# A change to a kernel

A Trainium2 kernel in raw Bass. Each change is traced through the code before it is run; then its result is given, and at the end why.

## The inputs

From the reference program:

~~~python
kernel_name = 'mk_seq_postln_d1_jaxref_r4_5de41b'
~~~

The reference program's inputs, by name, type and shape:

~~~text
L0_attn_embedded: float32 [8, 512, 256]
L0_attn_Wq: float32 [256, 256]
L0_attn_bq: float32 [256]
L0_attn_Wk: float32 [256, 256]
L0_attn_bk: float32 [256]
L0_attn_Wv: float32 [256, 256]
L0_attn_bv: float32 [256]
L0_attn_gamma: float32 [256]
L0_attn_beta: float32 [256]
L0_ffn_w1_w: float32 [1024, 256]
L0_ffn_w1_s: float32 [1024]
L0_ffn_w2_w: float32 [1024, 256]
L0_ffn_w2_s: float32 [1024]
L0_ffn_h1_w: float32 [1024, 1024]
L0_ffn_h1_s: float32 [1024]
L0_ffn_h2_w: float32 [1024, 1024]
L0_ffn_h2_s: float32 [1024]
L0_ffn_w3_w: float32 [256, 1024]
L0_ffn_w3_s: float32 [256]
~~~

## The kernel

This version passes the check below. Parts that the changes do not touch are left out, as marked.

~~~python
from contextlib import ExitStack
import concourse.bass as bass
from concourse import mybir
F32 = mybir.dt.float32
F32R = mybir.dt.float32r
I32 = mybir.dt.int32
U16 = mybir.dt.uint16
BF16 = mybir.dt.bfloat16
ALU = mybir.AluOpType
ACT = mybir.ActivationFunctionType
AX = mybir.AxisListType
P = 128
B, S, D = 8, 512, 256
H, HD = 16, 16
DH = 1024
QT = S // P
DT = D // P
HT = DH // P
QUAD = 4
NQUAD = H // QUAD
SPLIT = 4 * HD
ROWS = SPLIT + 2
VW = HD + 1
# ... lines 24 to 30 stand in the diff
WARM_UP = 9
SCALE = 1.0 / float(S) ** 0.5
HUGE = 1e30
STEPS = NQUAD * QT
RING = 4
LAG = 2
X_AT = (6, 8, 12, 13)
N_TILE = 9
N12 = QT * N_TILE
# ... lines 40 to 48 stand in the diff
                  w3T, s3, ident, out):
    base = (nc.sbuf_base + 63) // 64 * 64
    top = [base]
    def place(name, shape, dt, at=None):
# ... lines 53 to 59 left out
    def both(name, shape, at=None):
        rounded = place(name, shape, F32R, at)
        return rounded, rounded[:].bitcast(F32)
    def weights(name, tiles, width):
        at = top[0]
# ... lines 65 to 74 left out
    A = top[0]
# ... lines 76 to 81 left out
    QKlo, QKlo_f = both("qk_lo", [P, 2 * DT, S], A + 8 * KB)
    QKf = place("qk_full", [P, 2 * DT, S], F32, A + 16 * KB)
    QKhi, QKhi_f = both("qk_hi", [P, 2 * DT, S], A + 24 * KB)
# ... lines 85 to 87 left out
    hidC_lo, hidC_lof = both("hidC_lo", [P, HT, S])
    X2hi, X2hif = both("x2T_hi", [P, DT, S], C)
    X2lo, X2lof = both("x2T_lo", [P, DT, S], C + 4 * KB)
    SIL = place("gate", [P, 2, S], F32, C + 8 * KB)
    PT = place("probsT", [P, RING, QUAD, S], F32, C)
# ... lines 93 to 99 stand in the diff
    VXT = place("v_ones", [P, QT * VX + HD], F32)
    X = place("x_tok", [P, QT, D], F32)
    Vm = place("v_negative", [P, QT, D], F32, top[0])
    T1 = place("scaled_y", [P, QT, D], F32, top[0])
    OUT = place("out_tok", [P, QT, D], F32)
    GAM = place("gamma_b", [P, D], F32)
    BET = place("beta_b", [P, D], F32)
    BV = place("bv_b", [P, D], F32)
    S3 = place("s3_b", [P, D], F32)
    ID = place("ident_sb", [P, P], F32)
# ... lines 110 to 113 left out
    SC = place("scales", [P, 4, HT], F32)
    NEGM = place("neg_max", [P, 2, P], F32)
# ... lines 116 to 127 left out
    LOST1 = place("lost_row", [P, 1], F32)
    ONESF = place("ones_f", [P, 1], F32)
    FLAG = place("inexact", [1, 1], I32)
# ... lines 131 to 136 stand in the diff
        def sem(name):
            return ctx.enter_context(nc.semaphore(name))
# ... lines 139 to 150 stand in the diff
        qk_proj, v_proj = sem("qk_proj"), sem("v_proj")
        qk_biased = sem("qk_biased")
        qk_split = sem("qk_split")
        squared, squares_summed = sem("squared"), sem("squares_summed")
        range_known = sem("range_known")
        v_taken, v_step, v_ready = sem("v_taken"), sem("v_step"), sem("v_ready")
        scored = sem("scored")
        maxed = sem("maxed")
        max_turned = sem("max_turned")
        max_hi_done, max_split = sem("max_hi_done"), sem("max_split")
        scoredT = sem("scoredT")
        exp_done = sem("exp_done")
        probs_ready = sem("probs_ready")
        diag_ready = sem("diag_ready")
        pv_done = sem("pv_done")
        zT_taken = sem("zT_taken")
        rec_done, z_taken = sem("rec_done"), sem("z_taken")
        rstd_done, rstd_last_done = sem("rstd_done"), sem("rstd_last_done")
        norm_step, last_step = sem("norm_step"), sem("last_step")
        beta_added = sem("beta_added")
        x2_ready, x2_turned = sem("x2_ready"), sem("x2_turned")
        x2_hi_done, x2_split = sem("x2_hi_done"), sem("x2_split")
        ffn1, ffn23 = sem("ffn1"), sem("ffn23")
        gate_done, up_done, gelu_done = sem("gate_done"), sem("up_done"), sem("gelu_done")
        hi_done, lo_done = sem("hi_done"), sem("lo_done")
        y_done, y_taken, out_ready = sem("y_done"), sem("y_taken"), sem("out_ready")
        chunk_used = sem("chunk_used")
        block = ctx.enter_context(nc.Block())
        def per_batch(body):
            for b in range(B):
                body(b, b == 0, b == B - 1)
        def after(engine, s, b, n, count):
# ... lines 183 to 198 stand in the diff
                return 2 + which
            return 4 + (2 * m + 2 + which) % 4
        def bank23(m):
# ... lines 202 to 216 stand in the diff
            return PM[:, s % 2, :, :]
        CHUNKS = 2 * HT + 2 * 2 * HT + QT * 4
        def x2_part(part):
            if part == 0:
                return PS[:, 4:4 + DT, 0:X2_CUT], slice(0, X2_CUT)
            return PS[:, 0, 0:DT * P].rearrange("p (c s) -> p c s", c=DT), slice(X2_CUT, S)
        PIECES = [(src, w, raw, i, PIECE // w.shape[2])
                  for src, w, raw in ((w1T, W1, W1raw), (w2T, W2, W2raw), (h1T, G1, G1raw), (h2T, G2, G2raw),
                                      (w3T, W3, W3raw))
# ... lines 226 to 279 stand in the diff
            def store_rows(b):
# ... lines 281 to 312 stand in the diff
                head_group(1)
                c0 = 0
                for m in range(HT):
# ... lines 316 to 318 left out
                for layer, w in ((2, h1T), (3, h2T)):
                    for m in range(HT):
                        if (layer, m) == (2, 4):
                            head_group(2)
                        if (layer, m) == (3, 0):
                            head_group(3)
                        chunks(b, c0, 2, hidden(w, m))
                        c0 += 2
                if not last:
                    start_attention(b + 1)
# ... lines 329 to 344 stand in the diff
                    sp.dma_start(XT[:], xT[(b + 1) * D:(b + 2) * D, :].rearrange("(t p) s -> p t s", p=P)).then_inc(xT_in, 16)
# ... lines 346 to 358 stand in the diff
                if True:
                    sp.dma_start(out[(b - 1) * S:b * S, :].rearrange("(t p) d -> p t d", p=P), OUT[:]).then_inc(out_stored, 16)
                load_stacks(b, 3, True)
                if not last:
                    store_rows(b + 1)
# ... lines 364 to 370 left out
            sp.wait_ge(flag_set, 1)
            inexact = sp.value_load(FLAG[0:1, 0:1], min_val=0, max_val=1)
            with sp.If(inexact):
                from_first_feed_forward(True)
            with sp.Else():
                from_first_feed_forward(False)
            for t in range(QT):
# ... lines 378 to 384 stand in the diff
            nc.gpsimd.memset(MASK[:], 1.0).then_inc(masks_set, 1)
            nc.gpsimd.memset(ONE[:], 0.0).then_inc(masks_set, 1)
            pool.wait_ge(masks_set, 2)
# ... lines 388 to 393 stand in the diff
            def masks(b, s, bounded):
                kt = s % QT
# ... lines 396 to 406 left out
            def split_qk(b, parts):
                for n in parts:
                    after(pool, qk_biased, b, 2 * DT, n + 1)
                    nc.gpsimd.tensor_tensor(QKlo[:, n, :], QKf[:, n, :], QKhi_f[:, n, :],
                                            ALU.subtract).then_inc(qk_split, 1)
# ... lines 412 to 422 left out
            def attention(b, first, bounded):
                if bounded:
                    nc.gpsimd.memset(GRANT[:, 0:1], 0.0).then_inc(probs_ready, STEPS)
                for s in range(STEPS):
                    masks(b, s, bounded)
                    if first and s in ROUND_AT:
                        round_piece(BEFORE + ROUND_AT.index(s))
                    if s == 1 and not first:
                        rstd_last(b - 1)
                    if s in X_AT:
                        t = X_AT.index(s)
                        after(pool, x_in, b, 16, 16)
                        nc.gpsimd.tensor_tensor(XB[:, t, :], X[:, t, :], BET[:], ALU.add).then_inc(beta_added, 1)
                    t, norm = divmod(s - (QT + LAG), QT)
                    if t >= 0 and norm < 2:
                        rstd(b, t, norm)
            def body(b, first, last):
# ... lines 440 to 460 left out
                if last:
                    for t in range(QT):
# ... lines 463 to 468 stand in the diff
            pool.wait_ge(consts_in, 16 * N_CONSTS)
            pool.wait_ge(consts_set, 5)
            per_batch(body)
        @block.scalar
        def _(act):
            def take_x2_hi(b, part):
                after(act, x2_turned, b, 2, part + 1)
                src, dst = x2_part(part)
                nc.scalar.activation(X2hi[:, :, dst], src, ACT.Identity).then_inc(x2_hi_done, 1)
            def bias_qk(b, parts):
                for n in parts:
# ... lines 480 to 482 left out
                    nc.scalar.activation(QKhi[:, n, :], PS[:, bank_qk(n), :], ACT.Identity,
                                         bias=BQK[:, n:n + 1]).then_inc(qk_biased, 1)
# ... lines 485 to 488 left out
            def load_pair(n):
                src, w, raw, i, kts = PIECES[2 * n]
                act.dma_start(raw[:, i:i + 2, :].rearrange("p a (k m) -> p (a k) m", k=kts),
                              src.rearrange("(k p) m -> p k m", p=P)[:, i * kts:(i + 2) * kts, :]).then_inc(
# ... lines 493 to 501 left out
            def body(b, first, last):
# ... lines 503 to 519 left out
                for m in range(HT):
# ... lines 521 to 523 left out
                    nc.scalar.activation(SIL[:, m % 2, :], PS[:, bank1(m, 0, last), :], ACT.Silu,
                                         scale=SC[:, 0, m:m + 1]).then_inc(gate_done, 1)
                    if m < 2 * DT and not last:
                        square_qk(b + 1, m)
                for layer, full in ((2, hidC_full), (3, hidA_full)):
                    for m in range(HT):
                        after(act, ffn23, b, 2 * HT, (layer - 2) * HT + m + 1)
                        nc.scalar.activation(full[:, m, :], PS[:, bank23(m), :], ACT.Gelu,
                                             scale=SC[:, layer, m:m + 1]).then_inc(gelu_done, 1)
                if not last:
                    nc.scalar.activation(TABLE[:, 1:2], ONESF[:], ACT.Exp)
            act.wait_ge(consts_set, 1)
            nc.scalar.activation(TABLE[:, 0:1], ONESF[:], ACT.Identity)
            act.dma_start(WQ[:], wqT.rearrange("(t p) m -> p t m", p=P)).then_inc(q_w_in, 16)
            act.dma_start(BQK[:], bqk).then_inc(bqk_in, 16)
            for n in range(EARLY):
# ... lines 540 to 556 stand in the diff
            nc.vector.memset(ONESF[:], 1.0).then_inc(consts_set, 1)
            nc.vector.memset(ST_f[SPLIT:ROWS, :, 1, :, :], 1.0).then_inc(consts_set, 1)
            nc.vector.memset(VXT[:], 1.0).then_inc(consts_set, 1)
            nc.vector.memset(NEGM[:], 0.0).then_inc(consts_set, 1)
            nc.vector.memset(HALF[:], -0.5).then_inc(consts_set, 1)
            def take_v(b):
                after(dve, v_proj, b, QT, QT)
                after(dve, pv_done, b, STEPS, 0)
                nc.vector.tensor_tensor(
# ... lines 566 to 568 left out
                    ALU.add).then_inc(v_taken, 1)
            def v_rows():
                return VXT[:, 0:QT * VX].rearrange("p (r e) -> p r e", e=VW)[:, :, 0:HD]
            def guard_v(b, part):
                v, negative = v_rows(), Vm[:].rearrange("p t (h e) -> p (t h) e", e=HD)
                if part == 0:
                    after(dve, v_taken, b, 1, 1)
                    after(dve, out_stored, b, 16, -16)
                    nc.vector.tensor_scalar(negative, v, 0.0, None, ALU.min).then_inc(v_step, 1)
                else:
# ... lines 579 to 615 stand in the diff
                after(dve, zT_taken, b, NQUAD, g + 1)
                nc.vector.reciprocal(REC[:].rearrange("p (c e) -> p c e", e=1), ZB[:, :, HD:HD + 1]).then_inc(rec_done, 1)
                after(dve, rec_done, b, NQUAD, g + 1)
# ... lines 619 to 625 left out
            def first_norm(b, t, split_first=False):
# ... lines 627 to 630 left out
                nc.vector.tensor_tensor(Z[:, t, :], Z[:, t, :], X[:, t, :], ALU.add).then_inc(norm_step, 1)
# ... lines 632 to 656 left out
            def split_x2(b, part):
                after(dve, x2_hi_done, b, 2, part + 1)
                src, dst = x2_part(part)
# ... lines 660 to 707 left out
            def attention(b, first, last):
                if not first:
                    last_norm(b)
                for g in range(NQUAD):
                    if first and g == 2:
                        dve.wait_ge(lost_summed, len(PIECES))
                        nc.vector.tensor_reduce(LOST1[:], LOST[:, 0:len(PIECES)], AX.X, ALU.add).then_inc(lost_row_summed, 1)
                    if first and g == 3:
                        dve.wait_ge(lost_all_summed, 1)
                        nc.vector.tensor_scalar(FLAG[:], PS[0:1, 7, 0:1], 0.0, None, ALU.not_equal).then_inc(flag_set, 1)
                    take_z(b, g)
                    first_norm(b, g, last and g == NQUAD - 1)
                    second_norm(b, g)
            def body(b, first, last):
# ... lines 722 to 727 left out
                for m in range(HT):
                    after(dve, gate_done, b, HT, m + 1)
                    after(dve, ffn1, b, 2 * HT, 2 * m + 2)
                    if m == 0 and not last:
# ... lines 732 to 738 stand in the diff
                    after(dve, up_done, b, HT, m + 1)
                    nc.vector.tensor_copy(hidA_hi[:, m, :], hidA_full[:, m, :]).then_inc(hi_done, 1)
                    if not last and m in GUARD_AT:
                        guard_v(b + 1, GUARD_AT[m])
                for layer, full, hi in ((2, hidC_full, hidC_hi), (3, hidA_full, hidA_hi)):
# ... lines 744 to 772 stand in the diff
            def project_half(b, n, k):
                if n == 0 and k == 0:
# ... lines 775 to 779 left out
                ins = nc.tensor.matmul(PS[:, bank_qk(n), :], w[:, k, c * P:(c + 1) * P], XT[:, k, :],
                                       start=(k == 0), stop=(k == DT - 1))
                if k == DT - 1:
                    ins.then_inc(qk_proj, 1)
# ... lines 784 to 787 left out
            def project_v(b, tiles):
                if b == 0:
                    pe.wait_ge(v_w_in, 16)
                for t in tiles:
                    for k in range(DT):
                        ins = nc.tensor.matmul(PS[:, 2 + t // 2, t % 2 * D:(t % 2 + 1) * D],
# ... lines 794 to 842 stand in the diff
                    after_stack(pe, b, g, True)
                for pair in range(2):
# ... lines 845 to 852 stand in the diff
                    ins.then_inc(scoredT, 1)
            def values(b, s):
                g, kt = divmod(s, QT)
                bank = 4 + g % 2
# ... lines 857 to 863 left out
                lo, hi = kt * P, (kt + 1) * P
# ... lines 865 to 874 left out
                for j in range(QUAD):
                    h = g * QUAD + j
                    ins = nc.tensor.matmul(PS[32 * j:32 * j + HD, bank, lo:hi], VXT[:, kt * VX + VW * h:kt * VX + VW * h + HD],
                                           masked(s)[:, j, :], start=False, stop=(kt == QT - 1),
                                           skip_group_check=True)
                ins.then_inc(pv_done, 1)
            def turn_x2(b, part, last):
# ... lines 882 to 885 left out
                bank, tokens = x2_part(part)
                for t in range(tokens.start // P, tokens.stop // P):
                    after(pe, x2_ready, b, QT, t + 1)
                    for c in range(DT):
                        at = t * P - tokens.start
                        ins = nc.tensor.transpose(bank[:, c, at:at + P], X[:, t, c * P:(c + 1) * P], ID[:])
                ins.then_inc(x2_turned, 1)
            def feed_forward(b, last, general):
                chunk = [0]
# ... lines 895 to 904 stand in the diff
                            meanwhile(k)
                        if when is not None:
# ... lines 907 to 911 left out
                        for part in (0, 1):
# ... lines 913 to 918 left out
                            ins = nc.tensor.matmul(out, d if swapped else w, w if swapped else d,
                                                   start=(k == 0 and part == 0), stop=(k == kts - 1 and part == 1))
                        if general and k % per_chunk == per_chunk - 1 and k < kts - 1:
                            ins.then_inc(chunk_used, 1)
                    ins.then_inc(signal, 1)
# ... lines 924 to 956 left out
            pe.wait_ge(masks_set, 4)
            for _ in range(WARM_UP):
                nc.tensor.matmul(PS[:, 5, 0:P], MASK[:], MASK[:], start=True, stop=True)
            pe.wait_ge(q_w_in, 16)
            project(0, range(DT))
            pe.wait_ge(k_w_in, 16)
# ... lines 963 to 1001 stand in the diff
                    after(pe, qk_biased, b, 2 * DT, 2 * DT + 2)
                tokens = (slice(0, X2_CUT), slice(X2_CUT, S))[part]
                for which, w in ((0, W1), (1, W2)):
                    for k in range(DT):
                        for d in (X2hi, X2lo):
                            ins = nc.tensor.matmul(PS[:, bank1(m, which, last), tokens], w[:, k, m * P:(m + 1) * P],
                                                   d[:, k, tokens], start=(k == 0 and d is X2hi),
                                                   stop=(k == DT - 1 and d is X2lo), skip_group_check=True)
                    if part == 1:
                        ins.then_inc(ffn1, 1)
# ... lines 1012 to 1031 left out
            def from_first_feed_forward(general):
                def body(b, first, last):
                    if not first:
                        attention(b)
# ... lines 1036 to 1044 stand in the diff
            with pe.Else():
                from_first_feed_forward(False)
_INS = {
    "x": (B * S, D), "xT": (B * D, S), "wqT": (D, D), "wkT": (D, D), "wvT": (D, D), "bqk": (P, 2 * DT),
# ... lines 1049 to 1085 left out
~~~

## The check

Each version is built for the chip and then run in the instruction-level simulator with its race detector on. The run must end, and the outputs must be finite and agree with the reference within bounds. A version can fail by a data race, a semaphore race, a deadlock, NaN or inf, wrong values, a read of memory that it has not written, or a refusal by the build. The simulator fills memory that was never written with NaN and refuses most reads of bytes that still belong to an earlier tile.

## Change 1, to the kernel above

~~~diff
--- before.py
+++ after.py
@@ -24,7 +24,7 @@
 VX = H * VW
 EPS = 1e-5
 PIECE = 1024
-EARLY = 3
+EARLY = 2
 AHEAD = 3
 TEST_AT = (1, 3, 5, 7)
 ROUND_AT = (3, 5, 7, 9)
@@ -40,9 +40,11 @@
 N_LAST = 3 * QT + 1
 MAXES = H * QT // 2
 SAFE_SQUARES = 1e34
-FIRST_UNITS = H
-SPANS = ((0, 3), (3, 6), (6, 8))
-UNITS = NQUAD * len(SPANS)
+ROW_ORDER = (2, 3, 0, 1)
+UNITS = H * QT // 2
+GROUP_UNITS = UNITS // NQUAD
+HALF_UNITS = UNITS // 2
+SLOTS = UNITS + 2
 X2_CUT = 3 * P
 KB = 1024
 def build_program(nc, x, xT, wqT, wkT, wvT, bqk, bv, gamma, beta, w1T, w2T, h1T, h2T, scales,
@@ -93,7 +95,6 @@
     SQ = place("qk_squares", [P, 2 * DT, S], F32, C + 24 * KB)
     JUNK = place("low_halves", [P, 2, PIECE], BF16, C + 16 * KB)
     JUNK_LATE = place("low_halves_late", [P, 2, PIECE], BF16, A + 8 * KB)
-    RST, RST_f = both("first_stacks", [P, 2, QUAD, S], A + 8 * KB)
     XT = place("xT_sb", [P, DT, S], F32)
     ZB = place("z_blocks", [P, HD, 2 * HD], F32)
     ST, ST_f = both("stacks", [P, 2, 2, QUAD, S])
@@ -131,6 +132,7 @@
     UNBOUNDED = place("scores_unbounded", [1, 1], I32)
     assert top[0] <= nc.sbuf_usable_end, top[0] - nc.sbuf_usable_end
     qk_rows = nc.dram_tensor("qk_rows", [2, NQUAD, 2, HD, 2, 2 * S], F32, kind="Internal").ap()
+    zero_rows = nc.dram_tensor("zero_rows_d", [2, QUAD * S], F32, kind="Internal").ap()
     max_rows = nc.dram_tensor("max_rows_d", [2, H * QT * P], F32, kind="Internal").ap()
     with ExitStack() as ctx:
         PS = ctx.enter_context(nc.psum_tensor("PS", [P, 8, 512], F32))
@@ -139,12 +141,12 @@
         consts_in, q_w_in, k_w_in = sem("consts_in"), sem("q_w_in"), sem("k_w_in")
         v_w_in, bqk_in = sem("v_w_in"), sem("bqk_in")
         pair_in = [sem(f"pair_in{n}") for n in range(11)]
-        first_rows_in = [sem("first_rows_in2"), sem("first_rows_in3")]
         xT_in, x_in = sem("xT_in"), sem("x_in")
         stack_in = [sem("stack_in0"), sem("stack_in1")]
         chunk_in = [sem("chunk_in0"), sem("chunk_in1")]
-        rows_stored, max_stored, out_stored = sem("rows_stored"), sem("max_stored"), sem("out_stored")
-        consts_set, masks_set = sem("consts_set"), sem("masks_set")
+        q_stored, k_stored, zeros_stored = sem("q_stored"), sem("k_stored"), sem("zeros_stored")
+        max_stored, out_stored = sem("max_stored"), sem("out_stored")
+        consts_set, masks_set, zeros_set = sem("consts_set"), sem("masks_set"), sem("zeros_set")
         w_rounded, lost_summed = sem("w_rounded"), sem("lost_summed")
         lost_row_summed, lost_all_summed = sem("lost_row_summed"), sem("lost_all_summed")
         flag_set = sem("flag_set")
@@ -183,16 +185,30 @@
             value = n * b + count
             if value > 0:
                 engine.wait_ge(s, value)
-        LOADS_S, LOADS_T = 6 * 16, 7 * 16
-        IN_PER_BATCH = 2 * LOADS_S + 2 * LOADS_T
+        LOADS, ZEROS, MAX = 6 * 16, 16, 16
         def after_stack(engine, b, group, transposed):
-            loads_s = LOADS_S if b == 0 else 2 * LOADS_S
-            had = (loads_s + (group // 2) * LOADS_T + LOADS_T) if transposed else (group // 2 + 1) * LOADS_S
-            after(engine, stack_in[group % 2], b, IN_PER_BATCH, had if b == 0 else had - LOADS_S)
+            buf = group % 2
+            batch = ZEROS + 2 * LOADS + 2 * MAX + LOADS
+            had = b * batch - (ZEROS if b else 0)
+            zeros = ZEROS if b else 0
+            first = ROW_ORDER.index(group) < 2
+            if not transposed:
+                had += zeros + LOADS if first else zeros + 2 * LOADS
+            else:
+                had += zeros + 2 * LOADS + (2 * MAX + LOADS if first else MAX)
+            engine.wait_ge(stack_in[buf], had)
         def step(layer, m, k):
             return ((layer - 2) * HT + m) * HT + k
-        UNIT_AT = {4 + 8 * u + 6 * (u // (UNITS // 2)): u for u in range(UNITS)}
-        TURN_AT = {54: 0, 108: 1}
+        SLOT_AT = {4 + 3 * slot: slot for slot in range(SLOTS)}
+        def unit_of(slot):
+            part, i = divmod(slot, HALF_UNITS + 1)
+            return None if i == HALF_UNITS else part * HALF_UNITS + i
+        def part_of(slot):
+            return slot // (HALF_UNITS + 1)
+        def half_of(part):
+            return 1 - part
+        def slot_bank(b, slot):
+            return ((0, 2, 4) if b else (4, 6, 0))[slot % 3]
         GUARD_AT = {2: 0, 5: 1}
         def bank1(m, which, last=False):
             if last and m == 2:
@@ -202,15 +218,10 @@
             return 6 + m % 2
         def bank_y(t):
             return 4 + (t + 2) % 4
-        def units_of(b):
-            return UNITS if b else FIRST_UNITS
-        def after_units(engine, s, b, count, per_unit=1):
-            done = FIRST_UNITS + (b - 1) * UNITS if b else 0
-            if per_unit * done + count > 0:
-                engine.wait_ge(s, per_unit * done + count)
+        def after_units(engine, s, b, count):
+            after(engine, s, b, UNITS, count)
         def bank_qk(n):
             return (6, 7, 0, 1)[n]
-        START_BANKS = (0, 4)
         def masked(s):
             if s == 0:
                 return PT[:, RING - 1, 0, :].rearrange("p (j q) -> p j q", j=QUAD)
@@ -226,54 +237,42 @@
                   for i in range(raw.shape[1])]
         BEFORE = len(PIECES) - len(TEST_AT)
         N_CONSTS = 6
+        def load_q(engine, group, r2):
+            engine.dma_start(ST_f[r2:SPLIT:2, group % 2, 0, :, :].rearrange("m (side pair) s -> m side (pair s)", pair=2),
+                             qk_rows[0, group].rearrange("side d part e -> (d part) side e")).then_inc(
+                                 stack_in[group % 2], 16)
+        def load_k(engine, group, r1, r2):
+            engine.dma_start(ST_f[2 * r1 + r2:SPLIT:4, group % 2, 1, :, :].rearrange("d (side pair) s -> d side (pair s)", pair=2),
+                             qk_rows[1, group, :, :, r2, :].rearrange("side d e -> d side e")).then_inc(
+                                 stack_in[group % 2], 16)
         @block.sync
         def _(sp):
             sp.dma_start(XT[:], xT[0:D, :].rearrange("(t p) s -> p t s", p=P)).then_inc(xT_in, 16)
             sp.dma_start(WK[:], wkT.rearrange("(t p) m -> p t m", p=P)).then_inc(k_w_in, 16)
             sp.dma_start(WV[:], wvT.rearrange("(t p) m -> p t m", p=P)).then_inc(v_w_in, 16)
-            sp.dma_start(SC[:], scales.rearrange("p (n t) -> p n t", n=4)).then_inc(consts_in, 16)
-            sp.dma_start(BV[:], bv.rearrange("(a d) -> a d", a=1).to_broadcast([P, D])).then_inc(consts_in, 16)
-            sp.dma_start(ID[:], ident).then_inc(consts_in, 16)
-            for t, src in ((GAM, gamma), (BET, beta), (S3, s3)):
-                sp.dma_start(t[:], src.rearrange("(a d) -> a d", a=1).to_broadcast([P, D])).then_inc(consts_in, 16)
-            def load_rows(stack, group, landed):
+            def load_stacks(b, group, transposed):
+                first = ROW_ORDER.index(group) < 2
+                if transposed:
+                    after(sp, scoredT, b, 2 * STEPS, 2 * QUAD * (group - 1))
+                elif first:
+                    after(sp, scoredT, b, 2 * STEPS, 2 * QUAD * (group + 1) - 2 * STEPS)
+                    after(sp, q_stored, b, 2 * 16, 2 * 16)
+                    after(sp, k_stored, b, 2 * 16, 2 * 16)
+                    if b:
+                        sp.wait_ge(zeros_stored, 16)
+                        sp.dma_start(ST_f[SPLIT:ROWS, group % 2, 0, :, :],
+                                     zero_rows.rearrange("r (h s) -> r h s", h=QUAD)).then_inc(stack_in[group % 2], 16)
+                else:
+                    after_units(sp, scored, b, (ROW_ORDER.index(group) - 1) * GROUP_UNITS)
+                for r2 in range(2):
+                    load_q(sp, group, r2)
                 for r1 in range(2):
-                    sp.dma_start(stack(slice(r1, P, 2))[:, 0:2, :].rearrange("m pair s -> m (pair s)"),
-                                 qk_rows[0, group].rearrange("side d part e -> (side d part) e")).then_inc(landed, 16)
                     for r2 in range(2):
-                        sp.dma_start(stack(slice(2 * r1 + r2, P, 4))[:, 2:4, :].rearrange("m pair s -> m (pair s)"),
-                                     qk_rows[1, group, :, :, r2, :].rearrange("side d e -> (side d) e")).then_inc(landed, 16)
-            def load_stacks(b, group, transposed):
-                n, back = 2 * H, 2 * QUAD * (group - 1)
-                if group >= 2:
-                    if transposed:
-                        after(sp, scoredT, b, n, back)
-                    else:
-                        after_units(sp, scored, b, (group - 1) * units_of(b) // NQUAD)
-                elif transposed:
-                    after_units(sp, scored, b, (group + 3 if b else group + 1) * units_of(b) // NQUAD)
-                else:
-                    after(sp, scoredT, b, n, back)
-                if group == 0 and not transposed:
-                    after(sp, rows_stored, b, 4 * 16, 4 * 16)
-                if not transposed:
-                    load_rows(lambda rows: ST_f[rows, group % 2, 0, :, :], group, stack_in[group % 2])
-                else:
-                    for r2 in range(2):
-                        sp.dma_start(ST_f[r2:SPLIT:2, group % 2, 0, :, :].rearrange("m (side pair) s -> m side (pair s)", pair=2),
-                                     qk_rows[0, group].rearrange("side d part e -> (d part) side e")).then_inc(
-                                         stack_in[group % 2], 16)
-                    for r1 in range(2):
-                        for r2 in range(2):
-                            sp.dma_start(ST_f[2 * r1 + r2:SPLIT:4, group % 2, 1, :, :].rearrange(
-                                "d (side pair) s -> d side (pair s)", pair=2),
-                                         qk_rows[1, group, :, :, r2, :].rearrange("side d e -> d side e")).then_inc(
-                                             stack_in[group % 2], 16)
-                    if b:
-                        load_max(b, group)
+                        load_k(sp, group, r1, r2)
+                if transposed:
+                    load_max(b, group)
             def load_max(b, group):
-                    if group % 2 == 0:
-                        after(sp, max_stored, b, 32, 16 * (group // 2 + 1))
+                    after(sp, max_stored, b, 32, 16 if half_of(0) == group // 2 else 32)
                     sp.dma_start(ST_f[SPLIT:ROWS, group % 2, 0, :, :],
                                  max_rows[:, group * QUAD * S:(group + 1) * QUAD * S].rearrange(
                                      "r (h s) -> r h s", h=QUAD)).then_inc(stack_in[group % 2], 16)
@@ -281,32 +280,36 @@
                 for part, values, done in ((0, QKhi_f, qk_biased), (1, QKlo_f, qk_split)):
                     for a in range(2):
                         after(sp, done, b, 2 * DT, (a + 1) * DT)
-                        sp.dma_start(qk_rows[a].rearrange("g side d part (pair s) -> part (g side d) pair s", pair=2)[part],
-                                     values[:, a * DT:(a + 1) * DT, :]).then_inc(rows_stored, 16)
+                        store_part(a, part, values)
+            def store_part(a, part, values):
+                sp.dma_start(qk_rows[a].rearrange("g side d part (pair s) -> part (g side d) pair s", pair=2)[part],
+                             values[:, a * DT:(a + 1) * DT, :]).then_inc((q_stored, k_stored)[a], 16)
             def chunks(b, first, count, source):
                 for c in range(first, first + count):
                     after(sp, chunk_used, b, CHUNKS, c - 1)
                     src, shape = source(c - first)
                     sp.dma_start(WB[:, c % 2, 0:shape[0] * shape[1]].rearrange("p (k m) -> p k m", m=shape[1]),
                                  src).then_inc(chunk_in[c % 2], 16)
-            def store_max(b, half):
-                after(sp, max_split, b, 2, half + 1)
+            def store_max(b, part):
+                half = half_of(part)
+                after(sp, max_split, b, 2, part + 1)
                 sp.dma_start(max_rows[:, half * MAXES * P:(half + 1) * MAXES * P].rearrange("r (q p) -> q r p", p=P),
                              MROW_f[:, half, :, :]).then_inc(max_stored, 16)
             def start_attention(b):
                 store_max(b, 0)
-                load_stacks(b, 0, True)
                 store_max(b, 1)
+                load_max(b, 0)
+                load_max(b, 1)
             def feed_forward(b, last, general):
                 def hidden(src, m):
                     return lambda c: (src.rearrange("(k p) m -> p k m", p=P)[:, 4 * c:4 * c + 4, m * P:(m + 1) * P], (4, P))
-                def head_group(g):
+                def head_group(i):
                     if not last:
-                        load_stacks(b + 1, g, False)
+                        load_stacks(b + 1, ROW_ORDER[i], False)
                 if not general:
                     if not last:
-                        for g in range(NQUAD):
-                            load_stacks(b + 1, g, False)
+                        for i in range(NQUAD):
+                            head_group(i)
                         start_attention(b + 1)
                     return
                 head_group(0)
@@ -329,16 +332,19 @@
                 for t in range(QT):
                     chunks(b, c0, 4, lambda c: (w3T.rearrange("(k p) m -> p k m", p=P)[:, 2 * c:2 * c + 2, :], (2, D)))
                     c0 += 4
-            store_rows(0)
-            for g in range(2):
-                load_stacks(0, g, False)
-            for g in range(2, NQUAD):
-                load_rows(lambda rows: RST_f[rows, g - 2, :, :], g, first_rows_in[g - 2])
-            load_stacks(0, 0, True)
-            load_stacks(0, 1, True)
-            store_max(0, 0)
-            load_max(0, 0)
-            load_max(0, 1)
+            sp.wait_ge(zeros_set, 1)
+            sp.dma_start(zero_rows.rearrange("r (h s) -> r h s", h=QUAD), ST_f[SPLIT:ROWS, 0, 0, :, :]).then_inc(zeros_stored, 16)
+            for a in range(2):
+                sp.wait_ge(qk_biased, (a + 1) * DT)
+                store_part(a, 0, QKhi_f)
+                sp.wait_ge(qk_split, (a + 1) * DT)
+                store_part(a, 1, QKlo_f)
+            sp.wait_ge(k_stored, 2 * 16)
+            for r2 in range(2):
+                load_k(sp, ROW_ORDER[0], 0, r2)
+            for group in ROW_ORDER[1:]:
+                load_stacks(0, group, False)
+            start_attention(0)
             def attention(b, first, last):
                 if not last:
                     after(sp, v_proj, b, QT, QT)
@@ -346,13 +352,9 @@
                 if first:
                     sp.dma_start(X[:], x[b * S:(b + 1) * S, :].rearrange("(t p) d -> p t d", p=P)).then_inc(x_in, 16)
                     load_stacks(b, 2, True)
-                    store_max(b, 1)
-                    load_max(b, 2)
                     load_stacks(b, 3, True)
-                    load_max(b, 3)
                     store_rows(b + 1)
                     return
-                load_stacks(b, 1, True)
                 load_stacks(b, 2, True)
                 after(sp, out_ready, b, QT, 0)
                 sp.dma_start(X[:], x[b * S:(b + 1) * S, :].rearrange("(t p) d -> p t d", p=P)).then_inc(x_in, 16)
@@ -378,7 +380,8 @@
                 sp.wait_ge(out_ready, QT * (B - 1) + t + 1)
                 sp.dma_start(out[(B - 1) * S + t * P:(B - 1) * S + (t + 1) * P, :], OUT[:, t, :]).then_inc(out_stored, 16)
             sp.wait_ge(out_stored, 16 * (B - 1 + QT))
-            sp.wait_ge(rows_stored, 4 * 16 * B)
+            sp.wait_ge(q_stored, 2 * 16 * B)
+            sp.wait_ge(k_stored, 2 * 16 * B)
             sp.wait_ge(max_stored, 2 * 16 * B)
         @block.gpsimd
         def _(pool):
@@ -388,6 +391,8 @@
             nc.gpsimd.affine_select(out=MASK[:], in_=MASK[:], compare_op=ALU.is_ge, fill=0.0, base=0,
                                     pattern=[[-1, P]], channel_multiplier=1).then_inc(masks_set, 1)
             nc.gpsimd.memset(ONE[:, HD:HD + 1], 1.0).then_inc(masks_set, 1)
+            pool.wait_ge(masks_set, 4)
+            nc.gpsimd.memset(ST_f[SPLIT:ROWS, :, 0, :, :], 0.0).then_inc(zeros_set, 1)
             def low_part(n_before, b, full, hi, lo, m):
                 after(pool, hi_done, b, 3 * HT, n_before + m + 1)
                 nc.gpsimd.tensor_tensor(lo[:, m, :], full[:, m, :], hi[:, m, :], ALU.subtract).then_inc(lo_done, 1)
@@ -463,6 +468,7 @@
                         after(pool, last_step, b, N_LAST, 4 * t + 4)
                         nc.gpsimd.tensor_tensor(NY[:, t:t + 1], VE[:, t:t + 1], HALF[:, t:t + 1],
                                                 ALU.pow).then_inc(rstd_last_done, 1)
+            pool.wait_ge(zeros_set, 1)
             split_qk(0, range(2 * DT))
             for n in range(BEFORE):
                 round_piece(n)
@@ -540,17 +546,28 @@
                 load_pair(n)
             act.wait_ge(bqk_in, 16)
             bias_qk(0, range(2 * DT))
+            act.wait_ge(zeros_set, 1)
+            act.wait_ge(q_stored, 2 * 16)
+            for r2 in range(2):
+                load_q(act, ROW_ORDER[0], r2)
             for n in range(2 * DT):
                 square_qk(0, n)
-            act.wait_ge(consts_in, 16 * N_CONSTS)
+            act.wait_ge(k_stored, 2 * 16)
+            for r2 in range(2):
+                load_k(act, ROW_ORDER[0], 1, r2)
+            act.dma_start(ID[:], ident).then_inc(consts_in, 16)
+            act.dma_start(SC[:], scales.rearrange("p (n t) -> p n t", n=4)).then_inc(consts_in, 16)
+            for t, src in ((BV, bv), (GAM, gamma), (BET, beta), (S3, s3)):
+                act.dma_start(t[:], src.rearrange("(a d) -> a d", a=1).to_broadcast([P, D])).then_inc(consts_in, 16)
             for n in range(BEFORE):
                 sum_lost(n)
                 if n == 2 * EARLY - 1:
-                    act.wait_ge(stack_in[0], LOADS_S)
+                    act.wait_ge(stack_in[ROW_ORDER[0] % 2], LOADS)
                     for pair in range(EARLY, EARLY + AHEAD):
                         load_pair(pair)
                 elif n % 2 and n >= 2 * EARLY and n // 2 + AHEAD < len(PIECES) // 2:
                     load_pair(n // 2 + AHEAD)
+            act.wait_ge(consts_in, 16 * N_CONSTS)
             per_batch(body)
         @block.vector
         def _(dve):
@@ -579,37 +596,33 @@
                     after(dve, v_step, b, 1, 1)
                     nc.vector.scalar_tensor_tensor(out=v, in0=v, scalar=0.0, in1=negative,
                                                    op0=ALU.max, op1=ALU.add).then_inc(v_ready, 1)
-            def row_max(b, unit, bank=0, sides=range(2)):
+            def row_max(b, slot):
+                unit, bank = unit_of(slot), slot_bank(b, slot)
                 after_units(dve, scored, b, unit + 1)
-                if b:
-                    group, span = divmod(unit, len(SPANS))
-                    lo, hi = SPANS[span]
-                    for side in range(2):
-                        at = (group % 2 * 2 + side) * 2 * QT
-                        nc.vector.tensor_reduce(NEGM[:, group // 2, at + lo:at + hi],
-                                                PS[:, 3 * side:3 * side + hi - lo, :], AX.X, ALU.max,
-                                                negate=True).then_inc(maxed, 1)
-                    return
-                i, half = divmod(unit, 2)
-                for side in sides:
-                    h = i // 2 * QUAD + i % 2 + 2 * side
-                    at = h % (H // 2) * QT + 2 * half
-                    nc.vector.tensor_reduce(NEGM[:, h // (H // 2), at:at + 2],
-                                            PS[:, bank + 2 * side:bank + 2 * side + 2, :], AX.X, ALU.max,
-                                            negate=True).then_inc(maxed, 1)
+                group, (j, pair) = ROW_ORDER[unit // GROUP_UNITS], divmod(unit % GROUP_UNITS, 2)
+                at = (group % 2 * QUAD + j) * QT + 2 * pair
+                nc.vector.tensor_reduce(NEGM[:, group // 2, at:at + 2], PS[:, bank:bank + 2, :], AX.X, ALU.max,
+                                        negate=True).then_inc(maxed, 1)
             def sum_squares(b):
                 after(dve, squared, b, 2 * DT, 2 * DT)
                 nc.vector.tensor_reduce(QSUM1[:], QSUM[:], AX.X, ALU.add).then_inc(squares_summed, 1)
-            def split_max(b, half, bank=0):
-                after(dve, max_turned, b, 2, half + 1)
+            def split_max(b, slot):
+                part, bank = part_of(slot), slot_bank(b, slot)
+                half = half_of(part)
+                after(dve, max_turned, b, 2, part + 1)
                 after(dve, max_stored, b, 32, 0)
                 nc.vector.tensor_copy(MROW[:, half, 0, :], PS[0:MAXES, bank, 0:P]).then_inc(max_hi_done, 1)
-                if half == 0:
+                if part == 0:
                     nc.vector.tensor_scalar(UNBOUNDED[:], PS[0:1, bank, P:P + 1], SAFE_SQUARES, 0.0,
                                             ALU.is_le, ALU.is_equal).then_inc(range_known, 1)
-                after(dve, max_hi_done, b, 2, half + 1)
+                after(dve, max_hi_done, b, 2, part + 1)
                 nc.vector.tensor_tensor(MROW[:, half, 1, :], PS[0:MAXES, bank, 0:P], MROW_f[:, half, 0, :],
                                         ALU.subtract).then_inc(max_split, 1)
+            def maxima(b, slot):
+                if unit_of(slot) is None:
+                    split_max(b, slot)
+                else:
+                    row_max(b, slot)
             def take_z(b, g):
                 after(dve, pv_done, b, STEPS, QT * (g + 1))
                 nc.vector.transpose(ZB[:], PS[:, 4 + g % 2, :].rearrange("p (r c) -> p c r", c=HD)).then_inc(zT_taken, 1)
@@ -732,7 +745,8 @@
                         after(dve, qk_split, b, 2 * DT, 4 * DT)
                     if m == 4 and not last:
                         sum_squares(b + 1)
-                        after(dve, rows_stored, b, 4 * 16, 8 * 16)
+                        after(dve, q_stored, b, 2 * 16, 4 * 16)
+                        after(dve, k_stored, b, 2 * 16, 4 * 16)
                     nc.vector.scalar_tensor_tensor(out=hidA_full[:, m, :], in0=PS[:, bank1(m, 1, last), :],
                                                    scalar=SC[:, 1, m:m + 1], in1=SIL[:, m % 2, :],
                                                    op0=ALU.mult, op1=ALU.mult).then_inc(up_done, 1)
@@ -744,29 +758,23 @@
                     for m in range(HT):
                         if not last:
                             for n in range(step(layer, m, 0), step(layer, m, HT)):
-                                if n in TURN_AT:
-                                    split_max(b + 1, TURN_AT[n])
-                                if n in UNIT_AT:
-                                    row_max(b + 1, UNIT_AT[n])
+                                if n in SLOT_AT:
+                                    maxima(b + 1, SLOT_AT[n])
                         after(dve, gelu_done, b, 2 * HT, (layer - 2) * HT + m + 1)
                         nc.vector.tensor_copy(hi[:, m, :], full[:, m, :]).then_inc(hi_done, 1)
                 if last:
                     final_norm(b)
                 else:
                     add_y(b, range(QT - 1))
+            dve.wait_ge(consts_set, 5)
+            for slot in range(SLOTS):
+                if slot == HALF_UNITS // 2:
+                    sum_squares(0)
+                maxima(0, slot)
             dve.wait_ge(consts_in, 16 * N_CONSTS)
-            dve.wait_ge(consts_set, 5)
             take_v(0)
             guard_v(0, 0)
             guard_v(0, 1)
-            sum_squares(0)
-            for unit in range(FIRST_UNITS):
-                bank = START_BANKS[unit % 2]
-                row_max(0, unit, bank, range(1))
-                if unit == FIRST_UNITS // 2:
-                    split_max(0, 0, START_BANKS[1])
-                row_max(0, unit, bank, range(1, 2))
-            split_max(0, 1, 6)
             per_batch(body)
         @block.tensor
         def _(pe):
@@ -794,49 +802,44 @@
                                                XT[:, k, t * P:(t + 1) * P], WV[:, k, :],
                                                start=(k == 0), stop=(k == DT - 1))
                     ins.then_inc(v_proj, 1)
-            def row_scores(b, unit, behind_turn=False, banks=(0,)):
-                group = unit // (units_of(b) // NQUAD)
-                if unit % (units_of(b) // NQUAD) == 0:
-                    if b == 0 and group >= 2:
-                        pe.wait_ge(first_rows_in[group - 2], LOADS_S)
-                    else:
-                        after_stack(pe, b, group, False)
-                if unit == 0:
+            def row_scores(b, slot):
+                unit, bank = unit_of(slot), slot_bank(b, slot)
+                place, at = divmod(unit, GROUP_UNITS)
+                group, (j, pair) = ROW_ORDER[place], divmod(at, 2)
+                if at == 0:
+                    after_stack(pe, b, group, False)
+                if slot == 0:
                     after(pe, qk_biased, b, 2 * DT, 2 * DT)
-                    after(pe, v_taken, b, 1, 1)
                     if b:
+                        after(pe, v_taken, b, 1, 1)
                         after(pe, gate_done, b - 1, HT, HT)
                         after(pe, up_done, b - 1, HT, HT)
-                elif unit >= len(banks):
-                    after_units(pe, maxed, b, 2 * (unit - len(banks) + 1), 2)
-                if behind_turn:
-                    after(pe, max_split, b, 2, 1)
-                def stack(place):
-                    return RST[:, group - 2, place, :] if b == 0 and group >= 2 else ST[:, group % 2, 0, place, :]
-                if b:
-                    lo, hi = SPANS[unit % len(SPANS)]
-                    products = [divmod(n, QT) for n in range(lo, hi)]
-                    base, apart = 0, 3
-                else:
-                    i, half = divmod(unit, 2)
-                    products = [(i % 2, 2 * half), (i % 2, 2 * half + 1)]
-                    base, apart = banks[unit % len(banks)], 2
-                for n, (pair, qt) in enumerate(products):
-                    for side in range(2):
-                        rows = slice(side * SPLIT, (side + 1) * SPLIT)
-                        ins = nc.tensor.matmul(PS[:, base + apart * side + n, :],
-                                               stack(pair)[rows, qt * P:(qt + 1) * P], stack(2 + pair)[rows, :],
-                                               start=True, stop=True)
+                elif slot >= 3:
+                    before = unit_of(slot - 3)
+                    if before is None:
+                        after(pe, max_split, b, 2, part_of(slot - 3) + 1)
+                    else:
+                        after_units(pe, maxed, b, before + 1)
+                for n in range(2):
+                    qt = 2 * pair + n
+                    ins = nc.tensor.matmul(PS[:, bank + n, :], ST[0:ROWS, group % 2, 0, j, qt * P:(qt + 1) * P],
+                                           ST[0:ROWS, group % 2, 1, j, :], start=True, stop=True)
                 ins.then_inc(scored, 1)
             def keep_warm(bank, products):
                 for _ in range(products):
                     nc.tensor.matmul(PS[:, bank, :], W1[:, 0, 0:P], W1[:, 0, 0:512], start=True, stop=True)
-            def turn_max(b, half, pairs, bank=0):
-                after_units(pe, maxed, b, pairs, 2)
-                if half == 0:
+            def turn_max(b, slot):
+                part, bank = part_of(slot), slot_bank(b, slot)
+                after_units(pe, maxed, b, (part + 1) * HALF_UNITS)
+                if part == 0:
                     after(pe, squares_summed, b, 1, 1)
                     nc.tensor.matmul(PS[0:1, bank, P:P + 1], QSUM1[:], ONESF[:], start=True, stop=True)
-                nc.tensor.transpose(PS[:, bank, 0:P], NEGM[:, half, :], ID[:]).then_inc(max_turned, 1)
+                nc.tensor.transpose(PS[:, bank, 0:P], NEGM[:, half_of(part), :], ID[:]).then_inc(max_turned, 1)
+            def row_maxima(b, slot):
+                if unit_of(slot) is None:
+                    turn_max(b, slot)
+                else:
+                    row_scores(b, slot)
             def scores_T(b, s):
                 g, kt = divmod(s, QT)
                 if kt == 0:
@@ -845,8 +848,8 @@
                     if s:
                         after(pe, exp_done, b, 2 * STEPS, 2 * s + pair - 1)
                     else:
-                        after(pe, max_split, b, 2, 2 if b else 1)
-                        after_units(pe, maxed, b, 2 * (units_of(b) if b else FIRST_UNITS - 1), 2)
+                        after(pe, v_taken, b, 1, 1)
+                        after(pe, max_split, b, 2, 2)
                     for j in (2 * pair, 2 * pair + 1):
                         ins = nc.tensor.matmul(PS[:, j, :], ST[0:ROWS, g % 2, 1, j, kt * P:(kt + 1) * P],
                                                ST[0:ROWS, g % 2, 0, j, :], start=True, stop=True)
@@ -895,10 +898,8 @@
                 def beside(n):
                     if last:
                         return
-                    if n in TURN_AT:
-                        turn_max(b + 1, TURN_AT[n], (TURN_AT[n] + 1) * UNITS)
-                    if n in UNIT_AT:
-                        row_scores(b + 1, UNIT_AT[n], behind_turn=UNIT_AT[n] == UNITS // 2)
+                    if n in SLOT_AT:
+                        row_maxima(b + 1, SLOT_AT[n])
                 def product(out, kts, weights, data, when, signal, per_chunk, swapped=False, meanwhile=None):
                     for k in range(kts):
                         if meanwhile is not None:
@@ -963,39 +964,43 @@
             project(0, range(DT, 2 * DT))
             project_v(0, range(QT))
             pe.wait_ge(consts_set, 5)
-            pe.wait_ge(consts_in, 16 * N_CONSTS)
-            for unit in range(FIRST_UNITS):
-                if unit >= FIRST_UNITS - 3:
+            pe.wait_ge(zeros_set, 1)
+            for slot in range(SLOTS):
+                if slot == HALF_UNITS:
+                    pe.wait_ge(consts_in, 16 * N_CONSTS)
+                if slot == SLOTS - 4:
                     pe.wait_ge(w_rounded, 1)
-                    after_units(pe, maxed, 0, 2 * (unit - 1), 2)
-                    keep_warm(START_BANKS[unit % 2], 2)
-                row_scores(0, unit, behind_turn=unit == FIRST_UNITS // 2 + 1, banks=START_BANKS)
-                if unit == FIRST_UNITS // 2:
-                    turn_max(0, 0, FIRST_UNITS, START_BANKS[1])
+                if slot >= SLOTS - 4 and unit_of(slot) is not None:
+                    after_units(pe, maxed, 0, unit_of(slot) - 1)
+                    keep_warm(slot_bank(0, slot), 1)
+                row_maxima(0, slot)
+            keep_warm(6, 10)
             scores_T(0, 0)
-            turn_max(0, 1, 2 * FIRST_UNITS, 6)
-            keep_warm(4, 2)
+            keep_warm(6, 2)
             for s in range(1, LAG):
                 scores_T(0, s)
-                keep_warm(4, 2)
+                keep_warm(6, 2)
             def attention(b):
                 for s in range(LAG, STEPS):
-                    if b == 0 and s == STEPS - 2:
-                        pe.wait_ge(lost_row_summed, 1)
-                        nc.tensor.matmul(PS[0:1, 7, 0:1], LOST1[:], ONESF[:], start=True, stop=True).then_inc(lost_all_summed, 1)
                     scores_T(b, s)
                     values(b, s - LAG)
                 if b < B - 1:
                     project_half(b + 1, 0, 0)
+                if b == 0:
+                    pe.wait_ge(lost_row_summed, 1)
+                    nc.tensor.matmul(PS[0:1, 7, 0:1], LOST1[:], ONESF[:], start=True, stop=True).then_inc(lost_all_summed, 1)
                 values(b, STEPS - 2)
+                inexact = None
                 if b < B - 1:
                     project_half(b + 1, 0, 1)
                     if b == 0:
                         pe.wait_ge(flag_set, 1)
+                        inexact = pe.value_load(FLAG[0:1, 0:1], min_val=0, max_val=1)
                     project_half(b + 1, 1, 0)
                 values(b, STEPS - 1)
                 if b < B - 1:
                     project_half(b + 1, 1, 1)
+                return inexact
             def first_layer(b, last, m, part):
                 after(pe, x2_split, b, 2, part + 1)
                 if m == 0 and part == 0 and not last:
@@ -1036,9 +1041,7 @@
                     next_projections(b, last, general)
                     feed_forward(b, last, general)
                 per_batch(body)
-            attention(0)
-            pe.wait_ge(flag_set, 1)
-            inexact = pe.value_load(FLAG[0:1, 0:1], min_val=0, max_val=1)
+            inexact = attention(0)
             pe.wait_ge(w_rounded, len(PIECES))
             with pe.If(inexact):
                 from_first_feed_forward(True)
~~~

### Trace

1. Hunks in order.
- `EARLY` goes from 3 to 2.
- `ROW_ORDER=(2,3,0,1)`, `UNITS=32`, `GROUP_UNITS=8`, `HALF_UNITS=16`, `SLOTS=34`.
- `RST` is removed. DRAM `zero_rows` is added.
- `rows_stored` splits into `q_stored` and `k_stored`. `zeros_stored` and `zeros_set` are new.
- `after_stack` is recounted. `SLOT_AT` and `slot_bank` are new.
- SP: `load_q` and `load_k` fill `ST` in the transposed layout only. Zero rows are stored once and reloaded per batch. `start_attention` does two stores, then `load_max` 0 and 1.
- Pool: memset of `ST_f[64:66,:,0]`.
- ACT: takes four loads of group 2 and the constant loads.
- DVE and PE: slot-driven `row_max`, `split_max`, `row_scores`, `turn_max`. `take_v(0)` runs later.
- PE: `keep_warm` moves to bank 6. The `LOST1` matmul runs later and `value_load` earlier.

2. Do the `stack_in` counts match? Buffer 0, b=0:
- ACT issues 2 `load_q` and 2 `load_k`, SP 2 `load_k`: 96, and the wait is 96.
- Group 0 rows give 192. `load_max(0,0)` gives 208, matching `2*LOADS+MAX`.
- Transposed group 2 plus its max gives 320.
- For b=1, `had`=336−16=320, and zeros plus loads give 432. At b=7 the base is 2336.
- Buffer 1 follows the same sums with groups 3 and 1.

Each bundle is issued behind a `scored`, `scoredT` or `max_split` wait that follows PE's wait on the previous total, so no total is met by mixed increments. ACT's wait for 96 is met by the first six loads for the same reason.

3. Are stack overwrites ordered? `scoredT` gains 8 per group.
- First groups wait 32b−8 (group 2) and 32b (group 3): the previous batch's last reader of that buffer.
- Group 0 waits `scored` 32b+8 and group 1 waits 32b+16.
- Transposed groups 2 and 3 wait 32b+8 and 32b+16.
- `load_max(b,0)` follows `store_max(b,1)`, behind `max_split` 2b+2, `max_turned` and `maxed` 32b+32, so all `row_scores` reads of rows 64:66 are done.

PE's reads are covered.

4. Values. Q lands on partition 4d+2·part+r2. K lands on 4d+2·r1+r2 with part r2. All four hi/lo products are summed. Rows 64:66 are zeros against ones, from the memset at b=0 (`pe.wait_ge(zeros_set, 1)`) and from `zero_rows` later. Part 0 covers groups 2 and 3, which write `NEGM[:,1]`, and `half_of(0)=1`. Group 3, j=3, pair=1 gives `at`=30, inside `MAXES`=32. The matmul operands have the form `ST[0:ROWS,...]`, float32r, 66 rows from partition 0, one bank per output. The indexing is consistent.

5. PSUM at b=0, banks (4,6,0) in pairs.
- Banks 6, 7, 0, 1 are free after `qk_biased` 4, waited at slot 0. V stays in banks 2 and 3.
- Slot 3 waits `maxed` 1.
- Slot 16 turns in bank 6 after `maxed` 16.
- Slot 17 waits `maxed` 15. Slot 19 reuses bank 6 after `max_split` 1.
- `keep_warm` at slot 30 (unit 29) waits `maxed` 28, and bank 4 was last used by unit 26, which needs 27.
- Slot 33 turns in bank 4 after `maxed` 32, so `keep_warm(6,10)` finds bank 6 read out.
- `scores_T(0,0)` writes banks 0–3 after `v_taken` 1 and `max_split` 2.

For b>0, banks 0–5 sit behind `gate_done` and `up_done`, and `bank23` uses 6 and 7. The last slot is n=103<128. `bank_y` reaches 4 and 5 after PE's wait for all 32 maxima. No bank conflict appears.

6. Deadlock? Slot 16 at n=52 needs slot 15 (n=49), which DVE reaches after `gelu_done` of m=5, already fed by PE. In the general path `head_group(2)` waits `scored` 8 (n=25, m=3) before the chunks of m=4, and group 0 is first needed at n=55. `head_group(3)` needs n=49 and is used at n=79. `lost_row_summed` comes at g=2, needing `pv_done` 8, and PE has given 14 by then. The bank-7 read stays ahead of `project_half(1,1,0)` through `flag_set`. No cycle is found.

7. Constants and pairs. `ID` is first read at slot 16, behind the `consts_in` wait. `BV` is read after DVE's wait, `SC` after ACT's. Pairs 0–1 load early, 2–4 at n=3, then 5 at n=5 up to 10 at n=15: all eleven. The bodies of `sum_lost`, `round_piece` and `square_qk` are left out.

8. The zero store. SP issues `sp.dma_start(zero_rows..., ST_f[SPLIT:ROWS, 0, 0, :, :]).then_inc(zeros_stored, 16)`, which reads partitions 64:66 of buffer 0, side 0. `start_attention(0)` calls `load_max(0, 0)`, which writes `ST_f[SPLIT:ROWS, 0, 0, :, :]`, the same bytes. Does any wait on the store's completion precede that write?
- The only `wait_ge(zeros_stored, 16)` stands under `if b:` in `load_stacks`, first reached for b=1 in `feed_forward`.
- In the preamble SP waits on `qk_biased`, `qk_split`, `k_stored`, `q_stored`, `scoredT` (value 0 for group 3, so skipped), `scored`, `max_split` and `max_stored` 32. None of these depends on `zeros_stored`.
- The Trainium skill, "DMA: Bandwidth & Descriptors", states that completion is not FIFO per issuing engine, and that the ordering a kernel author has between two DMAs is the first one's completion semaphore, not a shared queue.
- That page also says a semaphore write lands after earlier writes of the same DMA engine. The later 16-engine stores share engines with this two-row store, so the chip would likely finish the read long before. That is a side effect of the engine split, not a wait in the code.

The read and the later write have no semaphore between them on any schedule.

9. The remaining place: `load_max(b,2)` and `load_max(b,3)` wait for `max_stored` 32b+16, while two stores were in flight together on that semaphore. SP has already passed 32b+32 in `load_max(b,0)`, so both stores are complete and the weaker wait is redundant. It also comes after the access in step 8. Added space is DRAM only.

10. Weighing. Counts, banks, values and wait cycles close. The open fault is the write-after-read on `ST_f[64:66,0,0]` between the zero store and `load_max(0,0)`, present in batch 0 on every schedule. The values would probably be right, since the store is issued far earlier, so only the race detector can show it. The version passes only if queue order is credited between these two DMAs. The forecast is a data race, with the redundant `max_stored` wait a distant second.

Verdict before the run: it fails with a data race (chance of passing: 36 in 100).

### Result

The version passed the check. It also gave the right result on a Trainium2 chip.

## Why change 1 passed

A near version failed with a data race:

~~~text
RaceCondition: Serialization hazard (Pool instruction with Q7 core 4 writing SBUF partitions 64-79 then Pool instruction with Q7 core 0 writing SBUF partitions 64-79): the earlier instruction is Pool instruction #9 and engine Pool is only synchronized with Pool instructions through #6 when the current instruction issues; two Q7 cores both reading, or both writing, the same 16 SBUF partitions at the same time can corrupt data and hang the Pool engine (seen on trn2 hardware). Make the Pool engine wait for the earlier instruction's completion before it issues the current one.
Earlier instruction:
[cut]
~~~

From that version to this one:

~~~diff
--- before.py
+++ after.py
@@ -392,4 +392,5 @@
                                     pattern=[[-1, P]], channel_multiplier=1).then_inc(masks_set, 1)
             nc.gpsimd.memset(ONE[:, HD:HD + 1], 1.0).then_inc(masks_set, 1)
+            pool.wait_ge(masks_set, 4)
             nc.gpsimd.memset(ST_f[SPLIT:ROWS, :, 0, :, :], 0.0).then_inc(zeros_set, 1)
             def low_part(n_before, b, full, hi, lo, m):
@@ -468,4 +469,5 @@
                         nc.gpsimd.tensor_tensor(NY[:, t:t + 1], VE[:, t:t + 1], HALF[:, t:t + 1],
                                                 ALU.pow).then_inc(rstd_last_done, 1)
+            pool.wait_ge(zeros_set, 1)
             split_qk(0, range(2 * DT))
             for n in range(BEFORE):
~~~

The weak place is `nc.gpsimd.memset(ST_f[SPLIT:ROWS, :, 0, :, :], 0.0)`. The deciding rule comes from the message: two Q7 cores must not write the same 16 partitions at once. Cores count from the operand's start partition, so this memset, starting at 64, puts core 0 on partitions 64-79. A 128-partition Pool instruction puts core 4 there.

Without the waits, Pool was synchronized only through #6, likely by `pool.wait_ge(masks_set, 2)`. The earlier instruction #9 is likely `memset(ONE[:, HD:HD + 1], 1.0)` or the `affine_select`. Both stood in the old kernel, where the printed Pool operands around them all start at partition 0, so each core kept its partitions.

`pool.wait_ge(masks_set, 4)` waits for all four mask instructions. `pool.wait_ge(zeros_set, 1)` closes the mirror case, the memset against `split_qk` writing `QKlo` (not run alone).

The zero store against `load_max(0, 0)` stands in the passing version. It is a write after a read. The Trainium skill, "DMA: Bandwidth & Descriptors", states that within one queue of one engine a completed later descriptor implies that earlier ones have finished reading. The two-row store uses the lowest two engines. The later 128-partition `store_part` DMAs on SP's queue use all 16, and `sp.wait_ge(k_stored, 2 * 16)` awaits the two K stores among them in full. No run shows how the detector credits this.

The trace in hindsight. Step 8 went wrong at "That is a side effect of the engine split, not a wait in the code." It applied the warnings about unfinished writes to an unfinished read. It missed the same page's guarantee that an earlier descriptor has finished reading once a later one on that queue and engine completes. The shapes (2 rows, then 128 partitions) and `sp.wait_ge(k_stored, 2 * 16)`, which the step itself listed, supply the order. So the closing line of step 8 (no semaphore between the read and the write) and "open fault" in step 10 are false. Step 10's claim that a pass needs queue order "between these two DMAs" overlooks the awaited stores that stand between them. The weaker `max_stored` wait of step 9 also stands in the passing version, and that step closed it correctly.

Step 1 logged "Pool: memset of `ST_f[64:66,:,0]`" and omitted both new Pool waits. No step looked at the memset's neighbours on Pool. The start at partition 64, with a wait on each side, marked the real risk and its closure. The counts in steps 2, 3, 5 and 6 hold on a recount.

To carry over. When a change adds a Pool instruction whose operand starts at another partition than its neighbours', check for a completion wait on Pool before and after it. Before calling a race between a DMA's read and a later DMA's write, check whether a fully awaited DMA between them ran on the same queue and engines as the reading one.
